# A change to a kernel

A Trainium2 kernel in raw Bass. Each change is traced through the code before it is run; then its result is given, and at the end why.

## The inputs

From the reference program:

~~~python
kernel_name = 'mk_gnn_preln_d4_gnn_r32_c96c5f'
~~~

The reference program's inputs, by name, type and shape:

~~~text
x: float32 [3125, 64]
src: int32 [100000]
dst: int32 [100000]
edge_type_200: int32 [100000]
edge_weight: float32 [100000]
L0_gnn_emb_rel: float32 [200, 64]
L0_gnn_loop_weight: float32 [64, 64]
L0_gnn_attn_w1: float32 [192, 64]
L0_gnn_attn_w2: float32 [64, 1]
L1_gnn_W_msg: float32 [64, 64]
L1_gnn_b_msg: float32 [64]
L1_gnn_W_upd: float32 [128, 64]
L1_gnn_b_upd: float32 [64]
L3_gnn_W_att: float32 [64, 512]
L3_gnn_att_src: float32 [8, 64]
L3_gnn_att_dst: float32 [8, 64]
L3_gnn_bias_att: float32 [64]
L3_gnn_W1: float32 [64, 128]
L3_gnn_b1: float32 [128]
L3_gnn_W2: float32 [128, 64]
L3_gnn_b2: float32 [64]
L3_gnn_ln1_g: float32 [64]
L3_gnn_ln1_b: float32 [64]
L3_gnn_ln2_g: float32 [64]
L3_gnn_ln2_b: float32 [64]
~~~

## The kernel

This version passes the check below. Parts that the changes do not touch are left out, as marked.

~~~python
from contextlib import ExitStack
import concourse.bass as bass
from concourse import mybir
ALU = mybir.AluOpType
ACT = mybir.ActivationFunctionType
AX_X = mybir.AxisListType.X
F32 = mybir.dt.float32
BF16 = mybir.dt.bfloat16
I32 = mybir.dt.int32
U8 = mybir.dt.uint8
P = 128
RING = 16
HALF = RING // 2
# ... lines 14 to 16 left out
def free(ap, dims, offset=0):
    return bass.AP(ap.tensor, ap.offset + offset, [list(ap.ap[0]), *[list(d) for d in dims]])
# ... lines 19 to 26 left out
):
    N, D = x.shape
    E = src.shape[0]
    RELS = emb_rel.shape[0]
    H = att_src.shape[0]
    NP = 125
    NB = N // NP
    assert NB * NP == N and D == 64
    C = -(-E // (P * RING)) * RING
    EP = P * C
# ... lines 37 to 45 left out
    NW = NB * WB
# ... lines 47 to 49 left out
    W = NP + 1
    CW = WN * NB
    HOT = QB * (W + 4 * CW)
    assert PARTS * QB == WB and PARTS % 2 == 1 and NB % 2 == 1 and WB * WN == NP + 1
# ... lines 54 to 56 left out
    DP = DG * P
    PAD_TILE = C - 1
    assert TILES <= PAD_TILE and E <= EP - P
    OUT_OF_RANGE = 2.0 * EP
    HD = H * D
    BANK = 512
# ... lines 63 to 71 left out
    assert LT == C and TW16 * H == P
    assert CH * (SLOTS - 2) - 1 >= NW16 + K16 - (TILES + NW16 - 1) + CH
    L0_SLOTS = 14
    L0_STEPS = K // CH
    assert CH * (L0_SLOTS - 10) >= max(NB - 1, K - LT)
    LC = 512
    LG = 7
    LCHUNKS = EP // LC
    LGROUPS = LCHUNKS // LG
    TH = RELS // 2
    MIX = 3 * NB + 6
    assert LGROUPS * LG * LC == EP and MIX <= P
# ... lines 84 to 86 left out
    with ctx:
# ... lines 88 to 91 left out
        def dram(name, shape, dt=F32):
            return nc.dram_tensor(name, shape, dt).ap()
        d_code = dram("d_code", (4, EP), U8)
        d_score = dram("d_score", (LCHUNKS, LC))
        d_dense = dram("d_dense", (EP, 3))
        d_pos = dram("d_pos", (OG, P), I32)
        d_cnt = dram("d_cnt", (NB, P, N))
        d_wgt = dram("d_wgt", (NB, P, N))
        d_h0 = dram("d_h0", (N, D))
# ... lines 101 to 106 stand in the diff
        d_fa0 = dram("d_fa0", (EP, 1))
        d_fa3, d_fb3 = dram("d_fa3", (EP, 2 * H)), dram("d_fb3", (EP, H))
        d_al0, d_al3 = dram("d_al0", (EP, 1)), dram("d_al3", (EP, H))
        PS = ctx.enter_context(nc.psum_tensor("PS", [P, 8 * BANK], F32))
# ... lines 111 to 142 left out
        def over(parts, cols, dt=F32):
            at, n = taken[0], cols if dt != BF16 else cols // 2
            taken[0] += n
            assert taken[0] <= SLOTS * CH * D
# ... lines 147 to 149 left out
        HT = arena[0:D, NB * D:NB * D + N].rearrange("p (b n) -> p b n", b=NB)
        at = NB * D + N
        look_t = arena[:, at:at + 4 * P].bitcast(BF16).rearrange("p (s m) -> p s m", s=2)
        CODES = 3 * LG * LC // 4
        at = 2 * CODES
# ... lines 155 to 159 left out
        assert at + MIX + 1 <= L0_SLOTS * CH * D and NB * D + N + 4 * P <= L0_SLOTS * CH * D
        T2 = over(NP, NB * D).rearrange("p (b f) -> p b f", b=NB)
        AT0 = taken[0]
        big = sb("big", [P, NB * HD])
# ... lines 164 to 166 left out
        w_lin = big[:, 4 * C:5 * C]
# ... lines 168 to 170 left out
        notst = over(P, C + 8)
        negst = over(P, C + 8)
        cf_sum = sb("cf_sum", [2 * H, P])
# ... lines 174 to 191 left out
        alpha0 = bk
        tlo_b = dstl[:, 0:C // 2].bitcast(BF16)
# ... lines 194 to 199 stand in the diff
        srow_f = qa[:, 6 * C:6 * C + KP]
        ring = sb("ring", [P, RING, D])
        s_ring = sb("s_ring", [P, RING, P])
# ... lines 203 to 217 stand in the diff
        dhi_b = big[:, at + C // 2:at + C].bitcast(BF16)
        assert at + C <= big.shape[1]
        dense_lin = free(big[:, 9 * C:9 * C + 1], [[3, C], [1, 3]])
        drow = big[:, big.shape[1] - DG * P * 3:]
        dcols = qa[:, C:C + 3 * DP]
        d_lo, d_c, d_w = (dcols[:, j * DP:(j + 1) * DP] for j in range(3))
        tabs = big[:, 2 * N:2 * N + (5 * DP + 1) // 2].bitcast(BF16)
        assert 2 * N + (5 * DP + 1) // 2 <= big.shape[1] and DP % 2 == 0
        hots = qa[:, C:C + HOT].bitcast(BF16)
        iota_q = qa[:, C + HOT:C + HOT + QB * W // 2].bitcast(BF16)
        at = C + HOT + QB * W // 2
        ov_hot = qa[:, at:at + (W + 4 * CW) // 2].bitcast(BF16)
        assert at + (W + 4 * CW) // 2 <= qa.shape[1]
# ... lines 231 to 241 left out
        assert OG <= G16
# ... lines 243 to 246 left out
        assert 9 * TW + NW <= big.shape[1]
# ... lines 248 to 254 left out
        assert 2 * N <= L0_SLOTS * CH * D
# ... lines 256 to 261 left out
        GW = 500
        GROUPS = -(-N // GW)
        assert (NB - 1) % BB == 0 and T_ROW + 3 * D <= big.shape[1]
        def loads_before(turn, j):
            return turn * ((NB - 1) // BB + (j == 0))
        CB, HN = 4, H * NB
# ... lines 268 to 270 left out
        at = C * NB // 2
# ... lines 272 to 283 left out
        X = sb("X", [NP, NB, D])
# ... lines 285 to 306 left out
        SUMS = 4
# ... lines 308 to 312 left out
        norm = sb("norm", [NP, NB])
        start_i = sb("start_i", [NP, NB], I32)
        last_i = sb("last_i", [NP, NB], I32)
# ... lines 316 to 341 left out
        S = {n: sem(n) for n in names}
        R_UNITS = -(-KG // PERB)
        R_SB = 2 * R_UNITS
        def bank(j, parts, cols, at=0):
            return PS[0:parts, j * BANK + at:j * BANK + at + cols]
# ... lines 347 to 366 left out
        assert NCH % 2 == 0
# ... lines 368 to 377 left out
        assert QB * BANK // 2 <= 3 * BANK and 3 * CW <= BANK // 2
# ... lines 379 to 381 left out
        def _(sp):
# ... lines 383 to 388 left out
            sp.dma_start(dst_i[0:112, :], bass.AP(dst.tensor, dst.offset, [[C, 112], [1, C + 1]])).then_inc(S["edges_in"], 16)
            sp.dma_start(dst_i[112:FULL, :], bass.AP(dst.tensor, dst.offset + 112 * C, [[C, FULL - 112], [1, C + 1]])).then_inc(S["edges_in"], 16)
            sp.dma_start(dst_i[FULL:P, 0:REST], dst1[0:1, FULL * C:E]).then_inc(S["edges_in"], 16)
            sp.dma_start(prev_i[1:P, :], bass.AP(dst.tensor, dst.offset + C - 1, [[C, FULL], [1, 1]]), allow_slow_non_contiguous=True).then_inc(S["edges_in"], 16)
            edge_loads(w_lin, wt1)
# ... lines 394 to 412 left out
            sp.wait_ge(S["codes_ready"], 1)
            for j, t in enumerate(code_out):
# ... lines 415 to 420 stand in the diff
                for i in range(NCH):
                    h = i % 2
                    if turn == 0 and i == 18:
                        sp.wait_ge(S["fill_out"], 16 * NB)
                        sp.wait_ge(S["codes_out"], 16 * 4)
                        sp.dma_start(fa0, d_fa0.rearrange("(p c) k -> p (c k)", p=P)).then_inc(S["fill_in"], 16)
                    sp.wait_ge(S[f"stash_got{h}"], CH * 16 * stash_turns(turn, i))
                    sp.dma_start(d_stash[i], ring[:, HALF * h:HALF * (h + 1), :].rearrange("p s f -> p (s f)")).then_inc(S[f"stash_out{h}"], 16)
            sp.wait_ge(S["zero_ready"], 1)
            for d in (d_fa0, d_fa3, d_fb3):
                flat = d.rearrange("e k -> (e k)")
# ... lines 432 to 442 stand in the diff
                if turn:
                    sp.wait_ge(S["blk_used"], n0)
# ... lines 445 to 447 left out
                with sp.Fori(0, (NB - 1) // nb - 1) as i:
                    for b in range(nb):
                        sp.wait_ge(S["blk_used"], nb * i + (n0 + b + 1))
                        sp.dma_start(wide_in[:, b, :], d_blk[bass.ds(nb * i + (b + nb), 1)].rearrange("o p m -> p (o m)")).then_inc(S[f"blk_in{b}"], 16)
# ... lines 452 to 464 left out
        def _(pool):
# ... lines 466 to 470 left out
            nc.gpsimd.memset(w_lin[:, :], 0.0).then_inc(S["pads"], 1)
# ... lines 472 to 493 left out
            pool.sem_inc(S["hist_used"], RING)
            pool.sem_inc(S["agg_mm"], RING)
# ... lines 496 to 502 left out
            def tiles(turn, table, first, end):
                for i in range(first, end):
# ... lines 505 to 507 left out
                    for s in range(CH):
                        pool.indirect_dma_start(ring[:, HALF * h + s, :], None, table,
                                                bass.IndirectOffsetOnAxis(ap=idx_lin[:, CH * i + s:CH * i + s + 1], axis=0)).then_inc(S[f"stash_got{h}"], 16)
            def block_rows(table, into, done):
                for g in range(KG):
                    pool.indirect_dma_start(into[:, g * P:(g + 1) * P], None, table.rearrange("(t e) k -> t (e k)", e=P),
                                            bass.IndirectOffsetOnAxis(ap=tk_i[:, g:g + 1], axis=0)).then_inc(S[done], 16)
            def from_segments(table, into, w):
                into = packed(into, w)
                for b in range(NB):
                    pool.indirect_dma_start(into[:, b, :], None, table,
                                            bass.IndirectOffsetOnAxis(ap=last_i[:, b:b + 1], axis=0),
                                            bounds_check=EP - 1, oob_is_err=False).then_inc(S["nodes_in"], 16)
            def to_segments(table, w):
                vals = packed(nfill, w)
                for b in range(NB):
                    pool.indirect_dma_start(table, bass.IndirectOffsetOnAxis(ap=start_i[:, b:b + 1], axis=0),
                                            vals[:, b, :], None,
                                            bounds_check=EP - 1, oob_is_err=False).then_inc(S["fill_out"], 16)
# ... lines 527 to 529 left out
            pool.wait_ge(S["idx_ready"], 1)
            pool.wait_ge(S["fills_zero"], 16 * (1 + 2 * H + H))
            for b in range(NB):
                pool.indirect_dma_start(d_fa0, bass.IndirectOffsetOnAxis(ap=start_i[:, b:b + 1], axis=0), nfl[:, 1, b:b + 1], None,
                                        bounds_check=EP - 1, oob_is_err=False).then_inc(S["fill_out"], 16)
            pool.wait_ge(S["k5_ready"], 1)
            pool.wait_ge(S["dense_out"], 16)
            for g in range(DG):
                pool.indirect_dma_start(drow[:, g * 3 * P:(g + 1) * 3 * P], None, d_dense,
# ... lines 539 to 545 stand in the diff
            pool.wait_ge(S["alpha_out"], 16)
            block_rows(d_al0, alpha0, "rows_in")
            dst_rows = d_dst.rearrange("(t e) k -> t (e k)", e=P)
            for g in range(G16):
# ... lines 550 to 555 stand in the diff
            pool.wait_ge(S["scan_out"], 16)
            from_segments(d_max3, nmx, H)
            tiles(1, d_h3, 42, 43)
# ... lines 559 to 561 left out
            pool.wait_ge(S["scan_out"], 16 * 2)
            from_segments(d_sum3, nden, H)
            tiles(1, d_h3, 52, 53)
# ... lines 565 to 571 stand in the diff
                pool.indirect_dma_start(al_rows[0:n, g * P * H:(g + 1) * P * H], None, alpha_rows,
                                        bass.IndirectOffsetOnAxis(ap=tk16_i[0:n, g:g + 1], axis=0)).then_inc(S["rows_in"], 16)
            tiles(1, d_h3, 59, NCH)
        @block.scalar
        def _(act):
# ... lines 577 to 604 left out
            act.dma_start(free(r16_f, [[1, NW16], [1, 1]]), bass.AP(d_start.tensor, d_start.offset, [[0, 1], [TW16, NW16], [1, 1]]), allow_slow_non_contiguous=True).then_inc(S["r16_in"], 16)
# ... lines 606 to 608 left out
            for g in range(LGROUPS):
# ... lines 610 to 612 left out
                for j, q, first, n in ((0, 0, 0, NP), (1, 1, 0, TH), (2, 2, 0, 3 * NB), (3, 2, 3 * NB, 6)):
                    act.dma_start(buf[first:first + n, q, :], bass.AP(d_code.tensor, d_code.offset + j * EP + g * LG * LC, [[0, n], [1, LG * LC]])).then_inc(done, 16)
# ... lines 615 to 624 left out
            act.dma_start(qa[:, 0:C], d_score.rearrange("j m -> (j m)").rearrange("(p c) -> p c", p=P)).then_inc(S["score_in"], 16)
# ... lines 626 to 647 left out
            def store(i, c, u):
# ... lines 649 to 651 left out
                act.wait_ge(S["blk_ready"], b + 1 if i is None else 2 * i + (b + 1))
# ... lines 653 to 657 left out
                else:
                    act.dma_start(d_cnt[bass.ds(2 * i + b, 1)].rearrange("o p m -> p (o m)"), wide_c).then_inc(S[f"blk_out{u}"], 16)
# ... lines 660 to 680 left out
            nc.scalar.activation(qa[:, 0:C], qa[:, 0:C], ACT.Exp).then_inc(S["exp_done"], 1)
# ... lines 682 to 697 left out
            def target_rows(n, j):
                if j == 0:
                    act.wait_ge(S["tab_ready"], 1)
                nc.scalar.activation(t_row[:, j, :], T1[:, bass.ds(n, 1), :].rearrange("p a f -> p (a f)"), ACT.Copy)
# ... lines 702 to 735 left out
            w3 = H * C
            act.wait_ge(S["scan_ready"], 1)
            act.dma_start(d_max3.rearrange("(p c) k -> p (c k)", p=P), big[:, 0:w3]).then_inc(S["scan_out"], 16)
            act.wait_ge(S["fill_out"], 16 * NB * 2)
            act.dma_start(big[:, 0:2 * w3], d_fa3.rearrange("(p c) k -> p (c k)", p=P)).then_inc(S["fill_in"], 16)
            act.wait_ge(S["exp_in"], 2)
            nc.scalar.activation(packed(nself, H), packed(nself, H), ACT.Exp)
            nc.scalar.activation(qa[:, 0:w3], qa[:, 0:w3], ACT.Exp).then_inc(S["exp_done"], 1)
            act.wait_ge(S["scan_ready"], 2)
# ... lines 745 to 751 stand in the diff
            last.then_inc(S["acc_zero"], 1)
            for c in range(PREFILL):
# ... lines 754 to 785 left out
        def _(pe):
# ... lines 787 to 801 left out
            def l0_steps():
                zero_banks(0, 4)
                pe.wait_ge(S["steps_in"], 32)
                for j in range(L0_STEPS):
# ... lines 806 to 813 left out
                    for s in range(CH):
                        pe.wait_ge(S["s_ready"], j * CH + s + 1)
                        nc.tensor.matmul(PS[0:NP, bass.ds(to[s], D)], s_ring[:, (j * CH + s) % RING, 0:NP], arena[:, bass.ds(at[s], D)],
# ... lines 817 to 829 left out
            for g in range(2):
                mm = nc.tensor.transpose(bank(1, D, RELS // 2, g * RELS // 2), emb[:, g, :], ident[0:RELS // 2, 0:RELS // 2])
# ... lines 832 to 835 left out
            for j in range(3):
                mm = nc.tensor.matmul(bank(2, D, 1, j), w1T[:, j * D:(j + 1) * D], w2_col[:], start=True, stop=True)
            mm.then_inc(S["vproj"], 1)
# ... lines 839 to 842 left out
            for g in range(2):
                mm = nc.tensor.matmul(bank(6, TH, 1, 2 * P + g), embT[:, g * TH:(g + 1) * TH], vv[:, 2:3], start=True, stop=True)
            mm.then_inc(S["node_mm"], 1)
            for c in range(C):
# ... lines 847 to 854 stand in the diff
            pe.wait_ge(S["tri_in"], 1)
            nc.tensor.matmul(bank(7, P, NB, 2 * P), ones[0:NP, :], deg[:], start=True, stop=True)
            nc.tensor.matmul(bank(7, NP, NB, 3 * P), tri[:], deg[:], start=True, stop=True).then_inc(S["tri_done"], 1)
            pe.wait_ge(S["rank_in"], 1)
            for j in range(3):
                mm = nc.tensor.matmul(bank(j, P, NW // 3), ones[0:NP, :], rank_in[:, j * (NW // 3):(j + 1) * (NW // 3)], start=True, stop=True)
            mm.then_inc(S["r5_tr"], 1)
            pe.wait_ge(S["r5_row"], 1)
            for g in range(WG):
                mm = nc.tensor.matmul(bank(3, P, 1, g), tw(0)[0:1, g * P:(g + 1) * P], ones[0:1, 0:1], start=True, stop=True)
            mm.then_inc(S["r5_col"], 1)
# ... lines 866 to 899 left out
            def part_products(i, c):
# ... lines 901 to 904 left out
                for s in range(QB):
                    at = s % 2 * (BANK // 2)
                    lhs = hot_step(half, s, 0, NP)
                    nc.tensor.matmul(bank(3 * half + s // 2, NP, 2 * CW, at), lhs, hot_step(half, s, W, 2 * CW),
                                     start=(s % 2 == 0), stop=False, skip_group_check=True)
                    mm = nc.tensor.matmul(bank(3 * half + s // 2, NP, 2 * CW, at + CW), lhs, hot_step(half, s, W + 2 * CW, 2 * CW),
                                          start=False, stop=False, skip_group_check=True)
                mm.then_inc(S["part_done"], 1)
            def overflow(b):
                o0, o1 = [pe.value_load(ov_i[0:1, bass.ds(b + j, 1)], min_val=0, max_val=E // P + NB) for j in range(2)]
                with pe.Fori(o0, o1) as k:
                    pe.wait_ge(S["ov_ready"], k + 1)
                    pe.wait_ge(S["ov_used"], k + 1)
                    nc.tensor.matmul(bank(OV_BANK, NP, 2 * CW), ov_hot[:, 0:NP], ov_hot[:, W:W + 2 * CW], start=True, stop=False, skip_group_check=True)
                    nc.tensor.matmul(bank(OV_BANK, NP, 2 * CW, CW), ov_hot[:, 0:NP], ov_hot[:, W + 2 * CW:W + 4 * CW],
# ... lines 920 to 935 left out
            def chain(w, back=0):
                n = chains[0]
                pe.wait_ge(S["ends_ready"], n + 1)
                nc.tensor.transpose(bank(5, w, P), ends[:, 0:w], ident[:]).then_inc(S["ends_tr"], 1)
                pe.wait_ge(S["carry_in"], n + 1)
                nc.tensor.transpose(bank(6, P, w), carry_row[0:w, back:back + P], ident[0:w, 0:w]).then_inc(S["carry_tr"], 1)
                chains[0] += 1
            chain(1)
            chain(1)
            chain(1, 1)
            pe.wait_ge(S["drow0_ready"], 1)
# ... lines 947 to 952 stand in the diff
            turn_nodes(1)
            for b in range(NB):
                mm = nc.tensor.matmul(bank(0, NP, D, b * D), HT[:, b, :], wmu[:], start=True, stop=True)
            mm.then_inc(S["node_mm"], 1)
# ... lines 957 to 960 left out
            def count_block(n, slot_no, i):
                pe.wait_ge(S[f"blk_in{slot_no}"], 16 * i + 16)
                def product(g):
                    pe.wait_ge(S["ct_sb"], 7 * n + (g + 5))
                    for hi in range(PERB * g, min(PERB * g + PERB, NB)):
                        mm = nc.tensor.matmul(bank(0, NP, D, hi * D), blk_t[:, hi, 0:NP],
                                              t_row[:, slot_no, :],
                                              start=False, stop=False, skip_group_check=True)
                    mm.then_inc(S["ct_used"], 1)
# ... lines 970 to 984 left out
            for turn in (1, 2):
                pe.wait_ge(S["tab_ready"], turn + 1)
                for hi in range(NB):
                    slot_no = hi % BB
                    pe.wait_ge(S[f"blk_in{slot_no}"], 16 * (loads_before(turn, slot_no) + hi // BB + 1))
                    for g in range(GROUPS):
                        n = min(GW, N - GW * g)
                        mm = nc.tensor.matmul(bank(g, D, n), T1[:, hi, :], blk_in[:, slot_no, GW * g:GW * g + n],
                                              start=(hi == 0), stop=(hi == NB - 1))
                    mm.then_inc(S["blk_used"], 1)
# ... lines 995 to 1000 left out
            for b in range(NB):
                mm = nc.tensor.matmul(bank(7, NP, 2 * H, b * 2 * H), HT[:, b, :], w_asd[:], start=True, stop=True)
            mm.then_inc(S["node_mm"], 1)
# ... lines 1004 to 1009 left out
            def turn_hots(j, g):
                pe.wait_ge(S["look_hot"], g + 1)
                pe.wait_ge(S["look_t"], g + 1)
                for s in range(CB):
                    mm = nc.tensor.matmul(bank(4 + j, NP, P, s * P), free(look_hot[:, 0:1], [[CB, NP]], j * CB * W + s), ident_bf,
                                          start=True, stop=True)
                mm.then_inc(S["look_tr"], 1)
            def look_up(j, g):
                pe.wait_ge(S["look_t"], g + (1 + 2))
                pe.wait_ge(S["look_used"], g + 1)
                for s in range(CB):
                    for r in range(3):
                        mm = nc.tensor.matmul(bank(2 * j, P, HN, s * (BANK // 2)), look_t[0:NP, j, s * P:(s + 1) * P],
                                              src_parts[:, r * HN:(r + 1) * HN], start=(r == 0), stop=(r == 2), skip_group_check=True)
                mm.then_inc(S["look_mm"], 1)
# ... lines 1025 to 1051 left out
            for j in range(K16 // CH):
# ... lines 1053 to 1064 left out
                for s in range(CH):
                    mm = nc.tensor.matmul(PS[:, bass.ds(place[s] + j % SUMS * BANK, D)], marks[:, j % 2, s, :], arena[:, bass.ds(at[s], D)],
                                          start=False, stop=False, skip_group_check=True)
                mm.then_inc(S["step_mm"], 1)
            pe.wait_ge(S["step_added"], K16 // CH)
            for g in range(NPG + 1):
# ... lines 1071 to 1077 left out
                if g:
# ... lines 1079 to 1083 left out
                    for h in range(H):
                        mm = nc.tensor.matmul(bank(4 + (g - 1) % 2, D, n), watt[:, h * D:(h + 1) * D],
                                              free(arena[0:D, 0:1], [[P, n // TW16], [1, TW16]], AT0 + (g - 1) % 2 * PG * P + h * TW16),
                                              start=(h == 0), stop=(h == H - 1))
                    mm.then_inc(S["post_mm"], 1)
# ... lines 1089 to 1093 left out
            for j in range(-(-N // 500)):
                n = min(500, N - 500 * j)
                mm = nc.tensor.matmul(bank(j, P, n), w1_sb[:], free(HT[:, 0, 0:1], [[1, n]], 500 * j), start=True, stop=True)
            mm.then_inc(S["ff1"], 1)
            pe.wait_ge(S["ff1_sb"], 1)
            for b in range(NB):
                mm = nc.tensor.matmul(bank(0, NP, D, b * D), big[:, b * NP:(b + 1) * NP], w2_sb[:], start=True, stop=True)
            mm.then_inc(S["node_mm"], 1)
        @block.vector
        def _(v):
            v_ = nc.vector
            done = [0]
            def go(ins, wait=True):
                done[0] += 1
                ins.then_inc(S["dve"], 1)
                if wait:
                    v.wait_ge(S["dve"], done[0])
            def mark(name):
                v.wait_ge(S["dve"], done[0])
                v.sem_inc(S[name], 1)
# ... lines 1114 to 1144 left out
            go(v_.tensor_copy(iota_h.rearrange("p (c s) -> p c s", s=HALF), free(iota_row[:, 0:1], [[1, W], [0, HALF]])))
# ... lines 1146 to 1158 left out
            hi_f, lo_f, off = negst[:, 0:C], idx_f[:, 0:C], notst[:, 0:C]
            q_i = idx_f[:, 0:C].bitcast(I32)
            def digits(val):
                go(v_.tensor_scalar(hi_f, val, 0.5, 1.0 / NP, ALU.add, ALU.mult))
                go(v_.tensor_scalar(q_i, hi_f, 0.5, None, ALU.subtract))
# ... lines 1164 to 1174 left out
            go(v_.tensor_copy(dense_lin[:, :, 2], w_lin))
# ... lines 1176 to 1178 left out
                go(v_.tensor_copy(t, code))
            mark("codes_ready")
# ... lines 1181 to 1190 stand in the diff
            go(v_.tensor_scalar(negst[:, 0:C + 1], notst[:, 0:C + 1], 1.0, BIG, ALU.subtract, ALU.mult))
            for j in range(2):
                go(v_.tensor_reduce(cnt[:, j:j + 1], notst[:, j:C + j], AX_X, ALU.min))
# ... lines 1194 to 1196 left out
            go(v_.tensor_copy(cf_sum[:], bank(4, 2 * H, P)))
            go(v_.tensor_scalar(cf_max[:], cf_sum[:], 1.0, BIG, ALU.subtract, ALU.mult))
            go(v_.tensor_copy(cb_sum[:], bank(4, H, P, P)))
            go(v_.tensor_scalar(cb_max[:], cb_sum[:], 1.0, BIG, ALU.subtract, ALU.mult))
# ... lines 1201 to 1216 left out
            layer_norm(X[:], Hn[:])
            go(v_.tensor_scalar(Hn[:], Hn[:], 0.0, None, ALU.max))
# ... lines 1219 to 1235 stand in the diff
                n = min(PERB, NB - PERB * j)
                ps = bank(j, NP, PERB * P).rearrange("p (n c) -> p n c", c=P)
# ... lines 1238 to 1243 left out
            for j in range(3):
# ... lines 1245 to 1247 left out
                if j < 2:
                    go(v_.tensor_tensor(st[:, 0, :], st[:, 0, :], u_to, ALU.subtract))
# ... lines 1250 to 1258 stand in the diff
            go(v_.tensor_tensor_scan(R[:, 1:NB + 1], ones[:, 0:NB], bank(7, P, NB, 2 * P), 0.0, ALU.mult, ALU.add))
            go(v_.memset(R[:, 0:1], 0.0))
            go(v_.tensor_tensor(start, bank(7, NP, NB, 3 * P), R[0:NP, 0:NB], ALU.add))
            go(v_.tensor_scalar(has, deg[:], 0.0, None, ALU.is_equal))
# ... lines 1263 to 1265 left out
            go(v_.tensor_scalar(last_i[:], tmp, 1.0, None, ALU.subtract))
            mark("idx_ready")
            go(v_.tensor_tensor(rank_in.rearrange("p (b u) -> p b u", b=NB), bc(start, WB),
                                free(sel5[:, 0:1], [[0, NB], [1, WB]]), ALU.mult))
            mark("rank_in")
            v.wait_ge(S["r5_tr"], 1)
            v.wait_ge(S["dense_out"], 16)
            R5, firsti, lasti, t0, n5, one, off5 = tw(0), tw(1, True), tw(2, True), tw(3), tw(4), tw(5), tw(6)
            for j in range(3):
                go(v_.tensor_copy(R5[:, j * (NW // 3):(j + 1) * (NW // 3)], bank(j, P, NW // 3)))
            go(v_.memset(R5[:, NW:WG * P], float(E)))
            mark("r5_row")
            go(v_.memset(one, 1.0))
            go(v_.tensor_tensor(t0[:, 0:NW], R5[:, 1:NW + 1], R5[:, 0:NW], ALU.subtract))
# ... lines 1280 to 1286 left out
            go(v_.tensor_tensor(off5[:, 0:NW], t0[:, 0:NW], n5[:, 0:NW], ALU.subtract))
            go(v_.scalar_tensor_tensor(n5[:, 0:NW], off5[:, 0:NW], -float(P), R5[:, 0:NW], ALU.mult, ALU.add))
            dd5 = one
            go(v_.tensor_tensor(dd5[:, 1:NW], n5[:, 1:NW], n5[:, 0:NW - 1], ALU.subtract))
# ... lines 1291 to 1295 left out
            go(v_.tensor_scalar(kf[:, WG:DG], kf[:, WG:DG], float(WG * P), None, ALU.subtract))
            for g in range(WG, DG):
                go(v_.tensor_scalar(n5[:, 1:NW], off5[:, 1:NW], kf[:, g:g + 1], None, ALU.is_le, ALU.add, accum_out=kw[:, g:g + 1]))
                go(v_.scalar_tensor_tensor(n5[:, 1:NW], off5[:, 1:NW], kf[:, g:g + 1], dd5[:, 1:NW], ALU.is_le, ALU.mult))
                go(v_.tensor_reduce(kt[:, g:g + 1], n5[:, 1:NW], AX_X, ALU.add))
# ... lines 1301 to 1304 left out
            go(v_.tensor_scalar(tk5_i[:], kt, float(EP - P), None, ALU.min))
            mark("k5_ready")
            go(v_.tensor_scalar(kq, kw, 0.5, 1.0 / WB, ALU.add, ALU.mult))
            go(v_.tensor_scalar(tk2i[:], kq, 0.5, None, ALU.subtract))
# ... lines 1309 to 1316 left out
            def window_tables():
# ... lines 1318 to 1321 left out
                def steps_of(starts, windows, k, groups, turn_tiles, slot_f, place_f):
                    firsti, lasti, t0, num, off, dd = t16(1, True), t16(2, True), t16(3), t16(4), t16(5), t16(6)
                    n = windows
                    go(v_.tensor_scalar(t0[:, 0:n], starts[:, 1:n + 1], 1.0, None, ALU.subtract))
# ... lines 1326 to 1365 left out
            for j in range(LCHUNKS + 1):
                if j == TABLES_AT + 1:
                    window_tables()
                if j < LCHUNKS:
# ... lines 1370 to 1374 left out
                    v_.tensor_scalar(lk[0:TH, 1, j % 2, :], buf[0:TH, 1, o:o + LC], tk2[0:TH, 0:1], None, ALU.is_equal).then_inc(S["lk_hot"], 1)
                if j:
# ... lines 1377 to 1380 left out
                    v_.scalar_tensor_tensor(lk[0:MIX, 2, (j - 1) % 2, :], buf[0:MIX, 2, o:o + LC], mix_id[0:MIX, :],
                                            bank((j - 1) % 4, MIX, LC), ALU.is_equal, ALU.mult).then_inc(S["lk_prod"], 1)
# ... lines 1383 to 1405 left out
            def part_hots(i, c):
                half, k = c % 2, of_part(i, c, QB)
                v.wait_ge(S["part_done"], of_part(i, c) + 1)
                v_.tensor_tensor(hot(half, W, CW), c_iota, at_c[:, :, bass.ds(k, QB)], ALU.is_equal).then_inc(S["hot_ready"], 1)
# ... lines 1410 to 1413 left out
                v_.tensor_tensor(into, hits, at_w[:, :, :, bass.ds(k, QB)], ALU.mult).then_inc(S["one_ready"], 1)
# ... lines 1415 to 1422 left out
            def overflow(i, b, u):
# ... lines 1424 to 1426 left out
                with v.Fori(o0, o1) as k:
                    place = v.value_load(pos_i[0:1, bass.ds(k, 1)], min_val=0, max_val=W_LAST)
                    v.wait_ge(S["ov_mm"], k + 1)
                    v_.tensor_tensor(free(ov_hot[:, 0:1], [[1, CW], [1, 1]], W), free(iota_bf[:, 0:1], [[1, CW], [1, 1]]),
                                     at_c[:, :, bass.ds(k + WG * P, 1)], ALU.is_equal).then_inc(S["ov_hot"], 1)
# ... lines 1432 to 1434 left out
                    v_.tensor_tensor(free(ov_hot[:, 0:1], [[CW, 3], [1, CW], [1, 1]], W + CW), free(ov_hot[:, 0:1], [[0, 3], [1, CW], [1, 1]], W),
                                     at_w[:, :, :, bass.ds(k + WG * P, 1)], ALU.mult).then_inc(S["ov_ready"], 1)
# ... lines 1437 to 1446 left out
                v.sem_inc(S["blk_ready"], 1)
# ... lines 1448 to 1487 left out
            MAXOP, SUMOP, FILLOP = (ALU.add, ALU.max), (ALU.mult, ALU.add), (ALU.mult, ALU.max)
            def scan_one(buf, out_buf, flags, cf, ops, neutral, back=0):
                def turned(t, n, first=0):
                    return bass.AP(t.tensor, t.offset + first + n - 1, [list(t.ap[0]), [-1, n]]) if back else t[:, first:first + n]
                out, fl, val = turned(out_buf, C), turned(flags[:, 0:C + 1], C, back), turned(buf, C)
                go(v_.tensor_tensor_scan(out, fl, val, neutral, *ops))
                go(v_.tensor_copy(ends[:, 0:1], out_buf[:, 0:1] if back else out_buf[:, C - 1:C]))
                n = chains[0]
                mark("ends_ready")
                v.wait_ge(S["ends_tr"], n + 1)
                rim = P if back else 0
                go(v_.memset(carry_row[0:1, rim:rim + 1], neutral))
                go(v_.tensor_tensor_scan(turned(carry_row[0:1, 1 - back:1 - back + P], P), turned(cf[0:1, :], P), turned(bank(5, 1, P), P), neutral, *ops))
                mark("carry_in")
                v.wait_ge(S["carry_tr"], n + 1)
                go(v_.tensor_copy(carry[:, 0:1], bank(6, P, 1)))
                go(v_.tensor_tensor_scan(out, fl, val, carry[:, 0:1], *ops))
                chains[0] += 1
            def softmax0():
                q = qa[:, 0:C]
                b0, b1, b2 = (big[:, 2 * N + j * C:2 * N + (j + 1) * C] for j in range(3))
                v.wait_ge(S["score_in"], 16)
                v.wait_ge(S["fill_in"], 16)
                scan_one(fa0, b0, notst, cf_sum, SUMOP, 0.0)
                go(v_.tensor_tensor(q, q, b0, ALU.add))
                go(v_.scalar_tensor_tensor(q, q, 0.01, q, ALU.mult, ALU.max))
                scan_one(q, b1, negst, cf_max, MAXOP, -BIG)
                scan_one(b1, b2, negst, cb_max, MAXOP, -BIG, 1)
                go(v_.tensor_tensor(q, q, b2, ALU.subtract))
# ... lines 1517 to 1519 left out
                scan_one(q, b1, notst, cf_sum, SUMOP, 0.0)
                scan_one(b1, b2, notst, cb_sum, FILLOP, 0.0, 1)
                go(v_.reciprocal(b0, b2))
                go(v_.tensor_tensor(q, q, b0, ALU.mult))
                mark("alpha_ready")
            def self_part():
                v.wait_ge(S["h3_out"], 16)
                for b in range(NB):
# ... lines 1528 to 1532 left out
                    go(v_.tensor_reduce(T2[:, b, :], t.rearrange("p (h f) -> p f h", h=H), AX_X, ALU.add))
                go(v_.tensor_tensor(T2[:], T2[:], vb(BA), ALU.add))
                go(v_.tensor_tensor(Hn[:], Hn[:], T2[:], ALU.add))
            def step_targets():
                v.wait_ge(S["drow0_in"], 16 * KG)
                for g in range(KG):
                    go(v_.tensor_scalar(dstl[:, g * P:(g + 1) * P], dstl[:, g * P:(g + 1) * P], k0[:, 3, g:g + 1], None, ALU.subtract))
                mark("drow0_ready")
            def softmax3(nh, slope):
                w = nh * C
                q = qa[:, 0:w]
# ... lines 1544 to 1546 left out
                mx, den, fill, me = packed(nmx, nh), packed(nden, nh), packed(nfill, 2 * nh), packed(nself, nh)
                go(v_.memset(nmx[:], -BIG))
                go(v_.memset(nden[:], 0.0))
# ... lines 1550 to 1556 stand in the diff
                go(v_.tensor_tensor(me, a_s, a_d, ALU.add))
                go(v_.scalar_tensor_tensor(me, me, slope, me, ALU.mult, ALU.max))
                go(v_.tensor_tensor(mx, mx, fill[:, :, 0:nh], ALU.add))
# ... lines 1560 to 1566 stand in the diff
                go(v_.tensor_tensor(q3, q3, fa[:, :, 0:nh], ALU.add))
                go(v_.scalar_tensor_tensor(q, q, slope, q, ALU.mult, ALU.max))
                go(v_.tensor_tensor(q3, q3, fa[:, :, nh:2 * nh], ALU.subtract))
                go(v_.tensor_scalar(q, q, 0.0, None, ALU.min))
                mark("exp_in")
# ... lines 1572 to 1578 stand in the diff
                go(v_.reciprocal(pack_b, den))
# ... lines 1580 to 1591 stand in the diff
                v_.tensor_scalar(s_ring[:, k % RING, 0:NP], iota_row[:, 0:NP], dstl[:, k:k + 1], alpha0[:, k:k + 1],
                                 ALU.is_equal, ALU.mult).then_inc(S["s_ready"], 1)
            v.wait_ge(S["agg_mm"], K + RING)
# ... lines 1595 to 1605 left out
            for g in range(G16):
                n = rows16(g)
                go(v_.tensor_scalar(dst16[0:n, g * P:(g + 1) * P], dst16[0:n, g * P:(g + 1) * P], k16[0:n, 3, g:g + 1], None, ALU.subtract))
            mark("rows16_ready")
            v.wait_ge(S["ct_used"], 7 * (NB + 1))
            go(v_.tensor_tensor(T1[:], agg_psum(), vb(BU), ALU.add))
# ... lines 1612 to 1617 stand in the diff
            go(v_.tensor_tensor(T1[:], Hn[:], bc(norm[:], D), ALU.mult))
            mark("tab_ready")
            v.wait_ge(S["neigh_tr"], 1)
            go(v_.tensor_tensor(T1[:], agg_psum(), bc(norm[:], D), ALU.mult))
            go(v_.tensor_tensor(T2[:], Hn[:], T1[:], ALU.add))
            go(v_.tensor_tensor(T1[:], T1[:], bc(norm[:], D), ALU.mult))
            mark("tab_ready")
            v.wait_ge(S["neigh_tr"], 2)
            go(v_.tensor_tensor(T1[:], agg_psum(), bc(norm[:], D), ALU.mult))
# ... lines 1627 to 1629 left out
            for j in range(2):
                go(v_.tensor_tensor(big[0:D, 0:HD], watt[:], att_b[:, j, :], ALU.mult))
                go(v_.tensor_reduce(w_asd[:, j * H:(j + 1) * H], big[0:D, 0:HD].rearrange("p (h c) -> p h c", h=H), AX_X, ALU.add))
# ... lines 1633 to 1639 left out
            go(v_.tensor_tensor(hot_hi.rearrange("p (c k) -> p c k", k=NB), free(iota_bf[:, 0:1], [[0, C], [1, NB]]),
                                free(hi_b[:, 0:1], [[1, C], [0, NB]]), ALU.is_equal))
            go(v_.tensor_copy(iota_look.rearrange("p (c s) -> p c s", s=CB), free(iota_row[:, 0:1], [[1, W], [0, CB]])))
            go(v_.tensor_copy(ident_bf, ident[:]))
            go(v_.tensor_copy(src_left.rearrange("p (h g) -> p h g", h=H), free(asd[:, 0, 0:1], [[1, H], [2 * H, NB]])))
            for r in range(3):
                part = src_parts[:, r * HN:(r + 1) * HN]
                go(v_.tensor_copy(part, src_left))
                if r < 2:
                    go(v_.tensor_tensor(src_left, src_left, part, ALU.subtract))
            at_look = free(lo_b[:, 0:1], [[0, W], [1, C]])
            hi_look = free(hot_hi[:, 0:1], [[NB, C], [0, H], [1, NB]])
            def look_hots(j, g):
                v.wait_ge(S["look_tr"], g + 1)
                v_.tensor_tensor(free(look_hot[:, 0:1], [[CB, W], [1, CB]], j * CB * W), iota_look.rearrange("p (c s) -> p c s", s=CB),
                                 at_look[:, :, bass.ds(CB * g, CB)], ALU.is_equal).then_inc(S["look_hot"], 1)
            def pick(j, g):
                v.wait_ge(S["look_mm"], g + (1 + 2))
                v.wait_ge(S["look_sum"], g + 1)
                v_.tensor_tensor(picked.rearrange("p (s h k) -> p s h k", s=CB, h=H),
                                 free(PS[:, 0:1], [[BANK // 2, CB], [NB, H], [1, NB]], 2 * j * BANK),
                                 hi_look[:, bass.ds(CB * g, CB), :, :], ALU.mult).then_inc(S["look_used"], 1)
            def sum_up(g):
                v.wait_ge(S["look_used"], g + (1 + 2))
                v_.tensor_reduce(qa[:, bass.ds(CB * H * g, CB * H)], picked.rearrange("p (s k) -> p s k", k=NB),
                                 AX_X, ALU.add).then_inc(S["look_sum"], 1)
# ... lines 1666 to 1696 left out
            for j in range(K16 // CH):
# ... lines 1698 to 1703 left out
                v_.tensor_tensor(acc[:, bass.ds(base, BANK)], acc[:, bass.ds(base, BANK)], bank(j % SUMS, P, BANK), ALU.add).then_inc(S["step_added"], 1)
# ... lines 1705 to 1748 left out
~~~

## The check

Each version is built for the chip and then run in the instruction-level simulator with its race detector on. The run must end, and the outputs must be finite and agree with the reference within bounds. A version can fail by a data race, a semaphore race, a deadlock, NaN or inf, wrong values, a read of memory that it has not written, or a refusal by the build. The simulator fills memory that was never written with NaN and refuses most reads of bytes that still belong to an earlier tile.

## Change 1, to the kernel above

~~~diff
--- before.py
+++ after.py
@@ -101,6 +101,7 @@
         d_h3 = dram("d_h3", (N, D))
         d_stash = dram("d_stash", (NCH, P, CH * D))
         d_dst = dram("d_dst", (EP, 1))
+        d_w, d_wsum = dram("d_w", (EP, 1)), dram("d_wsum", (EP, 1))
         d_start = dram("d_start", (N, 1))
         d_tab = dram("d_tab", (2 * G16 + 2 * KG, P), I32)
         d_max3, d_sum3 = dram("d_max3", (EP, H)), dram("d_sum3", (EP, H))
@@ -194,6 +195,7 @@
         thi_b = dstl[:, C // 2:C].bitcast(BF16)
         qa = sb("qa", [P, K16 * H])
         zrow = qa[:, 0:C]
+        w_edge, w_sum = qa[:, C:2 * C], qa[:, 2 * C:3 * C]
         fa0 = qa[:, 9 * C - 16:10 * C - 16]
         assert 10 * C - 16 <= K16 * H and C + 3 * DP <= 9 * C - 16
         srow_i = qa[:, 4 * C:4 * C + KP].bitcast(I32)
@@ -203,15 +205,13 @@
         s_flat = s_ring.rearrange("p s m -> p (s m)")
         s_bf = s_flat[:, 0:RING * W // 2].bitcast(BF16)
         HW = NB + 1
-        h_bf = s_flat[:, RING * W // 2:RING * W // 2 + RING * 4 * HW // 2].bitcast(BF16)
-        assert RING * W // 2 + RING * 4 * HW // 2 <= RING * P
+        h_bf = s_flat[:, RING * W // 2:RING * W // 2 + RING * HW // 2].bitcast(BF16)
+        assert RING * W // 2 + RING * HW // 2 <= RING * P
         lk = s_flat[:, 0:6 * LC // 2].bitcast(BF16).rearrange("p (q b m) -> p q b m", q=3, b=2)
         codes = [t.bitcast(U8).rearrange("p (q m) -> p q m", q=3) for t in (arena[:, 0:CODES], qa[:, C:C + CODES])]
         code_out = [qa[:, 8 * C + j * C // 4:8 * C + (j + 1) * C // 4].bitcast(U8) for j in range(4)]
         assert C % 4 == 0 and C + CODES <= 8 * C
         at = 12 * C
-        w3 = big[:, at:at + 3 * C // 2].bitcast(BF16).rearrange("p (j c) -> p j c", j=3)
-        at += 3 * C // 2
         iota_h = big[:, at:at + W * HALF // 2].bitcast(BF16)
         at += W * HALF // 2
         dlo_b = big[:, at:at + C // 2].bitcast(BF16)
@@ -415,6 +415,7 @@
                 sp.dma_start(d_code[j].rearrange("(p c) -> p c", p=P), t).then_inc(S["codes_out"], 16)
             sp.dma_start(d_dense.rearrange("(p c) k -> p (c k)", p=P), big[:, 9 * C:12 * C]).then_inc(S["dense_out"], 16)
             sp.dma_start(d_dst.rearrange("(p c) k -> p (c k)", p=P), junk[:, 0:C]).then_inc(S["dst_out"], 16)
+            sp.dma_start(d_w.rearrange("(p c) k -> p (c k)", p=P), w_lin).then_inc(S["dst_out"], 16)
             sp.wait_ge(S["h_ready"], 1)
             sp.dma_start(d_h0.rearrange("(b p) f -> p b f", p=NP), Hn[:]).then_inc(S["tab_out"], 16)
             def stash(turn):
@@ -432,11 +433,17 @@
                 for j in range(d.shape[1]):
                     sp.dma_start(flat[j * EP:(j + 1) * EP].rearrange("(p c) -> p c", p=P), zrow[:]).then_inc(S["fills_zero"], 16)
             stash(0)
+            sp.wait_ge(S["blk_ready"], NB)
+            sp.wait_ge(S["fill_in"], 16)
+            sp.wait_ge(S["dst_out"], 32)
+            sp.dma_start(w_edge, d_w.rearrange("(p c) k -> p (c k)", p=P)).then_inc(S["fill_in"], 16)
             sp.wait_ge(S["alpha_ready"], 1)
             sp.dma_start(d_al0.rearrange("(p c) k -> p (c k)", p=P), qa[:, 0:C]).then_inc(S["alpha_out"], 16)
             sp.wait_ge(S["blk_out0"], 32 * (NB // 2 + 2))
             sp.wait_ge(S["blk_out1"], 32 * (NB // 2 + 1))
             sp.wait_ge(S["alpha_out"], 16)
+            sp.wait_ge(S["alpha_ready"], 2)
+            sp.dma_start(d_wsum.rearrange("(p c) k -> p (c k)", p=P), w_sum).then_inc(S["alpha_out"], 16)
             sp.wait_ge(S["steps_in"], 32)
             for turn, d_blk in enumerate((d_cnt, d_wgt, d_wgt)):
                 n0, nb = turn * NB, BB
@@ -539,7 +546,7 @@
                                         bass.IndirectOffsetOnAxis(ap=tk5_i[:, g:g + 1], axis=0)).then_inc(S["drows_in"], 16)
             tiles(0, d_h0, 18, 40)
             pool.wait_ge(S["k16_ready"], 1)
-            pool.wait_ge(S["dst_out"], 16)
+            pool.wait_ge(S["dst_out"], 32)
             pool.wait_ge(S["codes_out"], 16 * 4)
             block_rows(d_dst, dstl, "drow0_in")
             tiles(0, d_h0, 40, NCH)
@@ -550,6 +557,10 @@
                 n = rows16(g)
                 pool.indirect_dma_start(dst16[0:n, g * P:(g + 1) * P], None, dst_rows,
                                         bass.IndirectOffsetOnAxis(ap=tk16_i[0:n, g:g + 1], axis=0)).then_inc(S["rows16_in"], 16)
+            pool.wait_ge(S["alpha_out"], 32)
+            for b in range(NB):
+                pool.indirect_dma_start(norm[:, b:b + 1], None, d_wsum, bass.IndirectOffsetOnAxis(ap=last_i[:, b:b + 1], axis=0),
+                                        bounds_check=EP - 1, oob_is_err=False).then_inc(S["nodes_in"], 16)
             pool.wait_ge(S["h3_out"], 16)
             tiles(1, d_h3, 0, 42)
             pool.wait_ge(S["nmx_ready"], 1)
@@ -565,7 +576,7 @@
             pool.wait_ge(S["fill_ready"], 2)
             to_segments(d_fb3, H)
             tiles(1, d_h3, 53, 59)
-            pool.wait_ge(S["alpha_out"], 16 * 2)
+            pool.wait_ge(S["alpha_out"], 16 * 3)
             alpha_rows = d_al3.rearrange("(t e) k -> t (e k)", e=P)
             for g in range(G16):
                 n = rows16(g)
@@ -745,7 +756,7 @@
             act.dma_start(d_sum3.rearrange("(p c) k -> p (c k)", p=P), big[:, 0:w3]).then_inc(S["scan_out"], 16)
             act.wait_ge(S["fill_out"], 16 * NB * 3)
             act.dma_start(big[:, w3:2 * w3], d_fb3.rearrange("(p c) k -> p (c k)", p=P)).then_inc(S["fill_in"], 16)
-            act.wait_ge(S["alpha_ready"], 2)
+            act.wait_ge(S["alpha_ready"], 3)
             act.dma_start(d_al3.rearrange("(p c) k -> p (c k)", p=P), qa[:, 0:w3]).then_inc(S["alpha_out"], 16)
             for j in range(NB * HD // BANK):
                 last = nc.scalar.activation(acc[:, j * BANK:(j + 1) * BANK], zero_bf[:], ACT.Copy)
@@ -847,8 +858,8 @@
                 h, s_ = c // HALF % 2, c % HALF
                 if s_ == 0:
                     pe.wait_ge(S["hist_s"], c // HALF + 1)
-                mm = nc.tensor.matmul(bank(7, NP, 4 * NB), free(s_bf[:, 0:1], [[HALF, NP]], h * W * HALF + s_),
-                                      free(h_bf[:, 0:1], [[HW * HALF, 4], [HALF, NB]], h * 4 * HW * HALF + s_),
+                mm = nc.tensor.matmul(bank(7, NP, NB), free(s_bf[:, 0:1], [[HALF, NP]], h * W * HALF + s_),
+                                      free(h_bf[:, 0:1], [[HALF, NB]], h * HW * HALF + s_),
                                       start=(c == 0), stop=(c == C - 1))
                 if s_ == HALF - 1:
                     mm.then_inc(S["hist_used"], HALF)
@@ -947,6 +958,7 @@
             turn_rows(dstl, 0)
             chain(1)
             chain(1, 1)
+            chain(1)
             pe.wait_ge(S["rows_in"], 16 * KG)
             turn_rows(alpha0, R_UNITS)
             l0_steps()
@@ -1181,10 +1193,6 @@
             digits(dstf)
             go(v_.tensor_copy(dlo_b, lo_f))
             go(v_.tensor_copy(dhi_b, hi_f))
-            for j in range(3):
-                go(v_.tensor_copy(w3[:, j, :], w_lin))
-                if j < 2:
-                    go(v_.tensor_tensor(w_lin, w_lin, w3[:, j, :], ALU.subtract))
             go(v_.tensor_copy(cnt[:, 0:1], prev_i))
             go(v_.tensor_tensor(notst[:, 1:C + 1], junk[:, 1:C + 1], dstf, ALU.is_equal))
             go(v_.tensor_tensor(notst[:, 0:1], dstf[:, 0:1], cnt[:, 0:1], ALU.is_equal))
@@ -1219,17 +1227,13 @@
             mark("h_ready")
             dlo_at = free(dlo_b[:, 0:1], [[0, W], [1, C]])
             dhi_at = free(dhi_b[:, 0:1], [[0, HW], [1, C]])
-            w_at = free(w3[:, 0, 0:1], [[C, 3], [0, HW], [1, C]])
             iota_d = iota_h.rearrange("p (c s) -> p c s", s=HALF)
             for i in range(C // HALF):
                 h, c = i % 2, i * HALF
                 v.wait_ge(S["hist_used"], HALF * (i + 1))
-                hot_d = free(h_bf[:, 0:1], [[HALF, HW], [1, HALF]], h * 4 * HW * HALF)
+                hot_d = free(h_bf[:, 0:1], [[HALF, HW], [1, HALF]], h * HW * HALF)
                 v_.tensor_tensor(free(s_bf[:, 0:1], [[HALF, W], [1, HALF]], h * W * HALF), iota_d, dlo_at[:, :, c:c + HALF], ALU.is_equal)
-                go(v_.tensor_tensor(hot_d, iota_d[:, 0:HW, :], dhi_at[:, :, c:c + HALF], ALU.is_equal))
-                v_.tensor_tensor(free(h_bf[:, 0:1], [[HW * HALF, 3], [HALF, HW], [1, HALF]], (h * 4 + 1) * HW * HALF),
-                                 free(h_bf[:, 0:1], [[0, 3], [HALF, HW], [1, HALF]], h * 4 * HW * HALF),
-                                 w_at[:, :, :, c:c + HALF], ALU.mult).then_inc(S["hist_s"], 1)
+                v_.tensor_tensor(hot_d, iota_d[:, 0:HW, :], dhi_at[:, :, c:c + HALF], ALU.is_equal).then_inc(S["hist_s"], 1)
             v.wait_ge(S["node_mm"], 1)
             v.wait_ge(S["hist_s"], C // HALF)
             for j in range(-(-NB // PERB)):
@@ -1250,9 +1254,8 @@
                     go(v_.tensor_tensor(st[0:TH, 1, 0:2], st[0:TH, 1, 0:2], t_to, ALU.subtract))
             mark("lk_ready")
             v.wait_ge(S["hist_used"], C + RING)
-            hist = bank(7, NP, 4 * NB)
+            hist = bank(7, NP, NB)
             go(v_.tensor_copy(deg[:], hist[:, 0:NB]))
-            go(v_.tensor_reduce(norm[:], hist[:, NB:4 * NB].rearrange("p (k b) -> p b k", b=NB), AX_X, ALU.add))
             mark("tri_in")
             v.wait_ge(S["tri_done"], 1)
             start, has, tmp = nfl[:, 2, :], nfl[:, 3, :], st[:, 0, :]
@@ -1550,7 +1553,7 @@
                 mark("nmx_ready")
                 scan_all(q, sm, nh, negst, cf_max, MAXOP, -BIG)
                 mark("scan_ready")
-                v.wait_ge(S["nodes_in"], 16 * NB)
+                v.wait_ge(S["nodes_in"], 16 * NB * 2)
                 a_s, a_d = asd[:, :, 0:H], asd[:, :, H:2 * H]
                 go(v_.tensor_copy(fill[:, :, 0:nh], a_d))
                 go(v_.tensor_tensor(mx, mx, a_s, ALU.max))
@@ -1560,7 +1563,7 @@
                 go(v_.scalar_tensor_tensor(fill[:, :, nh:2 * nh], mx, slope, mx, ALU.mult, ALU.max))
                 go(v_.tensor_tensor(me, me, fill[:, :, nh:2 * nh], ALU.subtract))
                 mark("fill_ready")
-                v.wait_ge(S["fill_in"], 16 * 2)
+                v.wait_ge(S["fill_in"], 16 * 3)
                 fbuf = big[:, 0:2 * w]
                 scan_all(fbuf, fbuf, 2 * nh, notst, cf_sum, SUMOP, 0.0)
                 v.wait_ge(S["dve"], done[0])
@@ -1572,7 +1575,7 @@
                 v.wait_ge(S["exp_done"], 2)
                 scan_all(q, sm, nh, notst, cf_sum, SUMOP, 0.0)
                 mark("scan_ready")
-                v.wait_ge(S["nodes_in"], 16 * NB * 2)
+                v.wait_ge(S["nodes_in"], 16 * NB * 3)
                 pack_b = packed(nfill, nh)
                 go(v_.tensor_tensor(den, den, me, ALU.add))
                 go(v_.tensor_scalar(den, den, SM_EPS, float(nh), ALU.add, ALU.mult))
@@ -1580,12 +1583,16 @@
                 go(v_.tensor_tensor(me, me, pack_b, ALU.mult))
                 mark("fill_ready")
                 self_part()
-                v.wait_ge(S["fill_in"], 16 * 3)
+                v.wait_ge(S["fill_in"], 16 * 4)
                 scan_all(fb, fb, nh, notst, cf_sum, SUMOP, 0.0)
                 v.wait_ge(S["dve"], done[0])
                 go(v_.tensor_tensor(q, q, fb, ALU.mult))
                 mark("alpha_ready")
             softmax0()
+            v.wait_ge(S["fill_in"], 32)
+            go(v_.memset(norm[:], 0.0))
+            scan_one(w_edge, w_sum, notst, cf_sum, SUMOP, 0.0)
+            mark("alpha_ready")
             v.wait_ge(S["rows_sb"], R_SB)
             for k in range(K):
                 v.wait_ge(S["agg_mm"], k + 1)
@@ -1612,6 +1619,7 @@
             go(v_.scalar_tensor_tensor(X[:], T1[:], 0.0, X[:], ALU.max, ALU.add))
             layer_norm(X[:], Hn[:])
             go(v_.tensor_scalar(Hn[:], Hn[:], 0.0, None, ALU.max))
+            v.wait_ge(S["nodes_in"], 16 * NB)
             go(v_.tensor_scalar(st[:, 1, :], norm[:], 1.0, None, ALU.max))
             inv_root()
             go(v_.tensor_copy(norm[:], st[:, 3, :]))
~~~

### Trace

Step 1. The hunks in order.
- `d_w` and `d_wsum` are added in DRAM, each (EP, 1).
- `w_edge` is `qa[:, C:2*C]` and `w_sum` is `qa[:, 2*C:3*C]`.
- `h_bf` shrinks to a quarter, and `w3` leaves `big`.
- SP stores `w_lin` to `d_w` on `dst_out`.
- After `stash(0)` SP loads `w_edge` on `fill_in`, then later stores `w_sum` to `d_wsum` on `alpha_out`.
- Pool's `dst_out` wait becomes 32. A gather of NB columns into `norm` is added on `nodes_in`, and pool's later `alpha_out` wait becomes 48.
- ACT waits `alpha_ready` 3.
- PE's histogram matmul narrows to NB columns, and one more `chain(1)` is added.
- The vector engine drops the `w3` split and the weight products, moves `hist_s` to the one-hot, and drops the `norm` reduce.
- The `nodes_in` and `fill_in` waits in `softmax3` rise by one unit. A `norm` memset, a scan, a mark and a `nodes_in` wait are added.

Step 2. Sizes, from printed lines. `LGROUPS * LG * LC == EP` gives C/4 a multiple of 7, and C is a multiple of 16, so C is a multiple of 112. The loops `tiles(1, d_h3, 59, NCH)` and `idx_lin[:, CH * i + s...]` fit CH = 8 and C = 784, NCH = 98. The waits `7 * (NB + 1)` with PERB of 4 fit NB = 25 (odd). `TW16 * H == P` suggests H = 8, so `big` is 25 * 512 = 12800 columns. `3 * CW <= BANK // 2` gives WN = 3, and `WB * WN == NP + 1` gives WB = 42. So NW = 1050 and WG = 9, with `R5[:, NW:WG * P]` reaching 1152. These are inferences.

Step 3. Histogram. The matmul reads `h_bf` at `h * HW * HALF + s_` with NB columns, and the vector engine writes at `h * HW * HALF`. Halves 0 and 1 match on both sides. The final one-hot carries `hist_s`, and the earlier `s_bf` write precedes it on the same engine. Both sides wait in the same counts (`hist_used`, HALF per iteration; 98 iterations). `hist[:, 0:NB]` feeds `deg`. The shape agrees.

Step 4. The chains. On the vector side `softmax0` prints five scans: forward, forward, back, forward, back. Then comes the new `scan_one(w_edge, ...)`, forward. PE now runs chain(1), (1), (1, 1), (1), (1, 1), (1). The n-th `ends_ready` meets the n-th chain, so there is no deadlock here.

Step 5. `alpha_ready`, `alpha_out`, `fill_in`. One engine marks `alpha_ready` to 1, 2, 3. SP waits `alpha_out` 16 before the `d_wsum` store takes it to 32. ACT's `d_al3` store takes it to 48 only after `alpha_ready` 3, which follows the vector engine's `nodes_in` 16*NB and hence the `d_wsum` store. `fill_in` goes 16, 32, 48, 64: SP waits 16 before the second load, and ACT's third follows `fill_out` 32*NB, behind `fill_ready`, behind the vector wait for 32. The counts hold.

Step 6. `nodes_in`. Norm's gathers come first on pool, and the vector engine waits 16*NB before `from_segments(d_max3...)` can start, since that needs `scan_ready`. 2*NB and 3*NB follow. The memset of `norm` precedes `alpha_ready` 2, which precedes the store and the gather. An empty node keeps 0, and `max(norm, 1)` follows. This holds.

Step 7. `w_edge` loads over `hots` (`qa[:, C:C + HOT]`, 784..3339). SP waits `blk_ready` NB first, and the last block's readiness presumably follows its PE products. Lines 1437 to 1446 are left out, so this is not pressed further.

Step 8. The source of the `d_w` store. `w_lin = big[:, 4 * C:5 * C]`, columns 3136..3919. SP issues `sp.dma_start(d_w..., w_lin).then_inc(S["dst_out"], 16)` after `d_dense` and `d_dst`. Question: what keeps the vector engine from rewriting those columns until the DMA has read them? Formerly the last use of `w_lin` was a vector instruction (the `w3` split), so no DMA had to be awaited.

Step 9. Next vector writers of `big`. After `r5_tr` the vector engine waits `v.wait_ge(S["dense_out"], 16)` and writes `R5, firsti, lasti, t0, n5, one, off5 = tw(0), tw(1, True), tw(2, True), ...`. These live in `big`, as `assert 9 * TW + NW <= big.shape[1]` shows; the `dense_out` wait is there because they reach into 9C..12C = 7056..9407. With TW at least 1152, nine tables plus NW take 11418 of 12800 columns. Any base is therefore at most 1382, and columns 3136..3919 fall among the tables: at base 0 they meet the end of `tw(2)`, `lasti`, and the start of `tw(3)`, `t0`. The filling of `lasti` stands in left-out lines, yet it must be filled before use.

Step 10. Does any wait cover it? `dense_out` belongs to the earlier DMA. The Trainium skill's DMA page says DMAs through one engine or queue are not ordered as to completion, and that the completion semaphore is the ordering available; here the `d_w` store is even issued after `d_dense`. The store's own increment raises `dst_out` from 16 to 32. Its printed waiters are SP before the `w_edge` load and pool before `block_rows(d_dst...)`. Pool reaches that wait only after `k16_ready`, which the vector engine should mark from `window_tables`, later than the `tw` writes. SP's wait follows `blk_ready` NB, later still. An unchanged vector wait for `dst_out` could ask at most 16, since 16 was the old total, and 16 does not cover two DMAs. So the chain back to the vector engine is missing.

Step 11. Could the histogram loop in between help? It runs 98 iterations, so in time the store probably ends first, and the values would be right. But the loop waits only on `hist_used`, from PE, which waits on vector marks; SP's DMA is not in that chain. A detector of unordered accesses sees a DMA read of `big` and a vector write with nothing between.

Step 12. PSUM after the new chain. `go(v_.tensor_copy(carry[:, 0:1], bank(6, P, 1)))` of the sixth scan comes after `alpha_ready` 1, while PE next waits `rows_in`, which depends only on `alpha_ready` 1, and runs `turn_rows(alpha0, R_UNITS)`. Previously the last bank 6 read came before that mark. The banks of `turn_rows` are left out, so this is a second possible conflict, not a settled one.

Step 13. `w_sum` reuse: `sum_up` writes `qa` only after the vector `nodes_in` wait, hence after the `d_wsum` store. This is ordered.

Step 14. Weighing. Arithmetic, counts and chains look consistent, so wrong values and deadlock rank low. The fault met first is the `d_w` store reading `w_lin` while the vector engine's window tables rewrite those columns of `big`, awaited only through `dense_out`. It is unordered on every schedule, though harmless in time. The sixth scan's bank 6 read is a further candidate of the same kind. The forecast is a data race, with doubt left by the hidden table lines.

Verdict before the run: it fails with a data race (chance of passing: 27 in 100).

### Result

The version was refused by the build.

~~~text
AssertionError: Cannot rearrange SBTensorHandle or PSumTensorHandle across different partitions
  line 1754, in kernel: gnn_four_layers(nc, *args)
  line 381, in gnn_four_layers: @block.sync
  line 418, in _: sp.dma_start(d_w.rearrange("(p c) k -> p (c k)", p=P), w_lin).then_inc(S["dst_out"], 16)
~~~

## Trying a fix

The message refuses to rearrange an on-chip tensor across partitions at line 418, the store to `d_w`. The change binds `d_w` to a DRAM tensor, but later the unchanged `d_lo, d_c, d_w = (dcols[:, j * DP:(j + 1) * DP] for j in range(3))` rebinds it to a slice of `qa`. The pattern `"(p c) k -> p (c k)"` then splits SBUF partitions. The `w_edge` load has the same slip. A separate DRAM name at all three places leaves the older name's readers alone. The refusal also hides the missing order of step 10 and the possible one of step 12: `dst_out` 32 before the `tw` tables that likely cover `w_lin`, and the sixth scan's bank 6 read before `turn_rows(alpha0, R_UNITS)`, whose banks are left out. One wait supplies each.

~~~diff
--- before.py
+++ after.py
@@ -102,5 +102,5 @@
         d_stash = dram("d_stash", (NCH, P, CH * D))
         d_dst = dram("d_dst", (EP, 1))
-        d_w, d_wsum = dram("d_w", (EP, 1)), dram("d_wsum", (EP, 1))
+        d_wedge, d_wsum = dram("d_wedge", (EP, 1)), dram("d_wsum", (EP, 1))
         d_start = dram("d_start", (N, 1))
         d_tab = dram("d_tab", (2 * G16 + 2 * KG, P), I32)
@@ -416,5 +416,5 @@
             sp.dma_start(d_dense.rearrange("(p c) k -> p (c k)", p=P), big[:, 9 * C:12 * C]).then_inc(S["dense_out"], 16)
             sp.dma_start(d_dst.rearrange("(p c) k -> p (c k)", p=P), junk[:, 0:C]).then_inc(S["dst_out"], 16)
-            sp.dma_start(d_w.rearrange("(p c) k -> p (c k)", p=P), w_lin).then_inc(S["dst_out"], 16)
+            sp.dma_start(d_wedge.rearrange("(p c) k -> p (c k)", p=P), w_lin).then_inc(S["dst_out"], 16)
             sp.wait_ge(S["h_ready"], 1)
             sp.dma_start(d_h0.rearrange("(b p) f -> p b f", p=NP), Hn[:]).then_inc(S["tab_out"], 16)
@@ -437,5 +437,5 @@
             sp.wait_ge(S["fill_in"], 16)
             sp.wait_ge(S["dst_out"], 32)
-            sp.dma_start(w_edge, d_w.rearrange("(p c) k -> p (c k)", p=P)).then_inc(S["fill_in"], 16)
+            sp.dma_start(w_edge, d_wedge.rearrange("(p c) k -> p (c k)", p=P)).then_inc(S["fill_in"], 16)
             sp.wait_ge(S["alpha_ready"], 1)
             sp.dma_start(d_al0.rearrange("(p c) k -> p (c k)", p=P), qa[:, 0:C]).then_inc(S["alpha_out"], 16)
@@ -961,4 +961,5 @@
             chain(1)
             pe.wait_ge(S["rows_in"], 16 * KG)
+            pe.wait_ge(S["alpha_ready"], 2)
             turn_rows(alpha0, R_UNITS)
             l0_steps()
@@ -1274,4 +1275,5 @@
             v.wait_ge(S["r5_tr"], 1)
             v.wait_ge(S["dense_out"], 16)
+            v.wait_ge(S["dst_out"], 32)
             R5, firsti, lasti, t0, n5, one, off5 = tw(0), tw(1, True), tw(2, True), tw(3), tw(4), tw(5), tw(6)
             for j in range(3):
~~~

The new name is not rebound in any printed line, so both rearranges act on DRAM. The `dst_out` wait counts two stores that SP issues after `codes_ready` alone, and `alpha_ready` 2 follows the sixth chain, which the tensor engine has already served, so neither wait should deadlock. Risk remains in left-out lines: another user of the `qa` columns under `w_edge` and `w_sum`, or an old `dst_out` wait for 16 that now counts only half. Chance of passing: 66 in 100.

The patched version passed the check.

The patched version passed, so the build takes the renamed tensor; it was not run on a chip. The rename cures the refusal. The waits on `dst_out` and `alpha_ready` were not tested alone, so no run shows either order was missing. The second guesses at the left-out banks of `turn_rows` and gives up its possible overlap with the sixth scan. The forecast's "after `codes_ready` alone" overlooks SP's left-out earlier lines.

## Why change 1 failed

The rule that decides the case is the one the build states: an `SBTensorHandle` or `PSumTensorHandle` may not be rearranged across different partitions, while an (EP, 1) DRAM tensor may be split by rows. A Python name means whatever it was last bound to when the engine body runs. Before the change no printed DRAM tensor was named `d_w`, so the later assignment `d_lo, d_c, d_w = ...`, which binds slices of `qa`, did no harm.

On a chip. The build refuses this version, so no program exists and nothing reaches a chip.

On a chip. The build refuses this version, so no program exists and nothing reaches a chip.

The trace in hindsight. Step 1 took "`d_w` and `d_wsum` are added in DRAM" as settled, and step 8 traced only the source of the store, `w_lin`. The destination name was never looked up. A search for other bindings of `d_w` would have shown the refusal before any run.

Steps 8 to 11 describe a different fault, the unordered read of `w_lin` against the table writes in `big`. No run shows it: the build stopped the first version, and the patched version already carries `v.wait_ge(S["dst_out"], 32)` before those tables.

No run shows the bank 6 suspicion of step 12 either. The patched version puts `pe.wait_ge(S["alpha_ready"], 2)` ahead of `turn_rows(alpha0, R_UNITS)`. Step 14 was wrong to rank the race as the first fault met.

To carry over. When a change adds a name to a long function, search the whole function for another assignment to that name before its uses run. Then check that the operand is still in the memory its declaration says.
